# A change to a kernel

A Trainium2 kernel in raw Bass. Each change is traced through the code before it is run; then its result is given, and at the end why.

## The inputs

From the reference program:

~~~python
kernel_name = 'mk_audio_tower_d1_tok_audfeat1024_r4_1b0c00'
~~~

The reference program's inputs, by name, type and shape:

~~~text
x: float32 [16, 375, 256]
L0_tok_W: float32 [256, 768]
L0_tok_b: float32 [256]
L0_attn_Wi: float32 [768, 256]
L0_attn_conv_w: float32 [384, 1, 4]
L0_attn_conv_b: float32 [384]
L0_attn_Wg: float32 [768, 384]
L0_attn_bg: float32 [768]
L0_attn_forget_base: float32 [384]
L0_attn_Wo: float32 [256, 384]
L0_ffn_w1: float32 [1024, 256]
L0_ffn_b1: float32 [1024]
L0_ffn_w2: float32 [256, 1024]
L0_ffn_b2: float32 [256]
~~~

## The kernel

This version passes the check below. Parts that the changes do not touch are left out, as marked.

~~~python
from contextlib import ExitStack
import concourse.bass as bass
from concourse import mybir
ALU = mybir.AluOpType
ACT = mybir.ActivationFunctionType
F32 = mybir.dt.float32
F32R = mybir.dt.float32r
P = 128
NSEQ = 16
T_IN = 375
DIM = 256
SHIFTS = (0, 3, 6)
T = T_IN - SHIFTS[-1]
TP = T + 1
TT = 123
NT = T // TT
KX = DIM // P
HID = 384
KH = HID // P
FF = 1024
KF = FF // P
PART = ((0, 5), (5, 8))
TAPS = 4
NJ = len(SHIFTS) * KX
LN_EPS = 1e-5
BETA_EPS = 1e-6
GATE_C = -8.0
S_CONVW, S_CONVB, S_BG, S_BASE, S_B1 = 0, 12, 15, 21, 24
S_COLS = 32
BANK_FG = (7, 0, 1, 5, 6, 4)
BANK_T2 = (2, 3)
BANK_TOK = (7, 0, 1)
BANK_E = (5, 6, 4, 2, 3, 1, 5, 6)
BANK_T1 = (7, 0)
BANK_U = (7, 0, 1)
BANK_GATE = (2, 3, 4)
BANK_ATT = (5, 6, 4)
BANK_FFN = 2
def need(eng, sem, value):
    if isinstance(value, int) and value <= 0:
        return
    eng.wait_ge(sem, value)
def at(i, k):
    return isinstance(i, int) and i == k
def tower(nc, xT, wtokT, wiT, wgT, woT, w1T, w2T, params, rows, out):
    with ExitStack() as ctx:
        def sb(name, shape, dt=F32):
            return ctx.enter_context(nc.sbuf_tensor(name, shape, dt))
        def sem(name):
            return ctx.enter_context(nc.semaphore(name))
        ps = ctx.enter_context(nc.psum_tensor("ps", [P, 8, 512], F32))
        tok_wh, tok_wl = sb("tok_wh", [P, NJ, DIM], F32R), sb("tok_wl", [P, NJ, DIM], F32R)
        wi_h, wi_l = sb("wi_h", [P, KX, 2 * HID], F32R), sb("wi_l", [P, KX, 2 * HID], F32R)
        wg_h, wg_l = sb("wg_h", [P, KH, 2 * HID], F32R), sb("wg_l", [P, KH, 2 * HID], F32R)
        wo_h, wo_l = sb("wo_h", [P, KH, DIM], F32R), sb("wo_l", [P, KH, DIM], F32R)
        w1_sign = sb("w1_sign", [P, KX, FF], F32R)
        w2_sign = sb("w2_sign", [P, KF, DIM], F32R)
        stage_a, stage_b = sb("stage_a", [P, 2048]), sb("stage_b", [P, 2048])
# ... lines 59 to 63 left out
        decay_c = sb("decay_c", [P, KH])
        sp = sb("sp", [P, 6, KH])
        ident = sb("ident", [P, P])
        ones = sb("ones", [P, P])
        mhalf = sb("mhalf", [P, NT])
        ln_bias = sb("ln_bias", [P, 1])
        x_raw = sb("x_raw", [P, 2, KX, T_IN])
        x_h, x_l = sb("x_h", [P, KX, T_IN], F32R), sb("x_l", [P, KX, T_IN], F32R)
        h = sb("h", [P, 2, NT, DIM])
        outb = sb("outb", [P, 2, NT, DIM])
        ffn_s = sb("ffn_s", [P, NT, DIM])
        xn1, xn2 = sb("xn1", [P, NT, DIM]), sb("xn2", [P, NT, DIM])
# ... lines 76 to 80 left out
        xa_h, xa_l = sb("xa_h", [P, KX, TP], F32R), sb("xa_l", [P, KX, TP], F32R)
# ... lines 82 to 90 left out
        stage_c = g[:, :, :].rearrange("p a b -> p (a b)")[:, 0:KH * 2 * HID]
        g_h, g_l = sb("g_h", [P, KF, T], F32R), sb("g_l", [P, KF, T], F32R)
        in_x = [sem("in_x0"), sem("in_x1")]
        in_tok, in_wi, in_wg, in_wo = sem("in_tok"), sem("in_wi"), sem("in_wg"), sem("in_wo")
        in_w1, in_w2, in_par, in_row = sem("in_w1"), sem("in_w2"), sem("in_par"), sem("in_row")
        out_stored = [sem("out_stored0"), sem("out_stored1")]
        consts_ready, ident_zero, ident_ready, pads_ready = (
            sem("consts_ready"), sem("ident_zero"), sem("ident_ready"), sem("pads_ready"))
        w_hi, w_lo = sem("w_hi"), sem("w_lo")
        sp_step, sp_exp = sem("sp_step"), sem("sp_exp")
        sign_part, signs_ready = sem("sign_part"), sem("signs_ready")
        abs_ready, alpha_sum, alpha_ready = sem("abs_ready"), sem("alpha_sum"), sem("alpha_ready")
        x_hi, x_split = sem("x_hi"), sem("x_split")
        tok_done, h_ready = sem("tok_done"), sem("h_ready")
# ... lines 105 to 107 left out
        xn1_ready, t1_done, xa_hi, xa_lo = sem("xn1_ready"), sem("t1_done"), sem("xa_hi"), sem("xa_lo")
        gi_done = sem("gi_done")
        tap0_ready, taps, u_hi, u_lo = sem("tap0_ready"), sem("taps"), sem("u_hi"), sem("u_lo")
        gate_ready = sem("gate_ready")
        fg_done, tanh_ready = sem("fg_done"), sem("tanh_ready")
# ... lines 113 to 117 left out
        xn2_ready, t2_done, xb_hi, xb_lo = sem("xn2_ready"), sem("t2_done"), sem("xb_hi"), sem("xb_lo")
        ff1_done, g_ready, g_hi, g_lo = sem("ff1_done"), sem("g_ready"), sem("g_hi"), sem("g_lo")
        ffn_done, ffn_scaled, outb_ready, out_ready = (
            sem("ffn_done"), sem("ffn_scaled"), sem("outb_ready"), sem("out_ready"))
        def raw(a):
            return a.bitcast(F32)
        def steps(eng, body):
            for i in (0, 1):
                body(i, i % 2)
            with eng.Fori(1, NSEQ // 2 - 1) as pair:
                body(2 * pair, 0)
                body(2 * pair + 1, 1)
            for i in (NSEQ - 2, NSEQ - 1):
                body(i, i % 2)
        def exists(i):
            return not isinstance(i, int) or 0 <= i < NSEQ
        block = ctx.enter_context(nc.Block())
        @block.sync
        def _(sp_eng):
            def load(n, p):
                need(sp_eng, x_split, n - 1)
                sp_eng.dma_start(x_raw[:, p], xT[n]).then_inc(in_x[p], 16)
            def store(n, p):
                need(sp_eng, out_ready, n + 1)
                sp_eng.dma_start(out[n], outb[0:TT, p]).then_inc(out_stored[p], 16)
            load(0, 0)
            sp_eng.dma_start(stage_a[:, 0:NJ * DIM], wtokT).then_inc(in_tok, 16)
            load(1, 1)
            sp_eng.dma_start(stage_c[:, :], wgT).then_inc(in_wg, 16)
            sp_eng.wait_ge(w_hi, 1)
            sp_eng.wait_ge(w_lo, 1)
            sp_eng.dma_start(stage_a[:, :], w1T).then_inc(in_w1, 16)
            def body(i, p):
                if exists(i + 2):
                    load(i + 2, p)
                if exists(i - 1):
                    store(i - 1, 1 - p)
# ... lines 155 to 159 left out
        def _(pool):
# ... lines 161 to 170 left out
            def split_x(n, p):
                pool.wait_ge(x_hi, n + 1)
                pool.tensor_tensor(x_l[:, :, :], x_raw[:, p], raw(x_h[:, :, :]), ALU.subtract).then_inc(x_split, 1)
            def rsqrt(n, which):
                pool.wait_ge(veps_ready[which], n + 1)
                pool.tensor_tensor(rstd[which][0:TT, :], var_eps[which][0:TT, :], mhalf[0:TT, :],
                                   ALU.pow).then_inc(rstd_ready[which], 1)
            def body(i, p):
                if exists(i + 1):
                    rsqrt(i + 1, 0)
                if exists(i + 2):
                    split_x(i + 2, p)
# ... lines 183 to 188 left out
                if exists(i - 1):
                    finish(i - 1, 1 - p)
            def finish(n, p):
                pool.wait_ge(outb_ready, n + 1)
                pool.wait_ge(ffn_scaled, n + 1)
                pool.tensor_tensor(outb[0:TT, p], outb[0:TT, p], ffn_s[0:TT], ALU.add).then_inc(out_ready, 1)
            split_x(0, 0)
            rsqrt(0, 0)
            split_x(1, 1)
            pool.wait_ge(in_row, 16)
            steps(pool, body)
            finish(NSEQ - 1, (NSEQ - 1) % 2)
        @block.scalar
        def _(act):
            act.dma_start(par[:, :], params).then_inc(in_par, 16)
            act.dma_start(row[:, :, :], rows.partition_broadcast(P)).then_inc(in_row, 16)
            act.dma_start(stage_b[:, 0:KX * 2 * HID], wiT).then_inc(in_wi, 16)
            act.wait_ge(sp_step, 2)
            act.activation(sp[:, 2], sp[:, 1], ACT.Exp, scale=-1.0).then_inc(sp_exp, 1)
            def hi_part(dst, src, arrived):
                act.wait_ge(arrived, 16)
                act.activation(dst, src, ACT.Copy).then_inc(w_hi, 1)
            def x_part(n, p):
                act.wait_ge(in_x[p], 8 * (n - p) + 16)
                need(act, tok_done, 3 * n)
                act.activation(x_h[:, :, :], x_raw[:, p], ACT.Copy).then_inc(x_hi, 1)
            x_part(0, 0)
            hi_part(tok_wh[:, :, :].rearrange("p a b -> p (a b)"), stage_a[:, 0:NJ * DIM], in_tok)
            hi_part(wi_h[:, :, :].rearrange("p a b -> p (a b)"), stage_b[:, 0:KX * 2 * HID], in_wi)
            hi_part(wg_h[:, :, :].rearrange("p a b -> p (a b)"), stage_c[:, :], in_wg)
            def xa_parts(n):
                for c in range(KX):
                    act.wait_ge(t1_done, 2 * n + c + 1)
                    if c == 0:
                        need(act, gi_done, 6 * n)
                    act.activation(xa_h[:, c, 0:T], ps[:, BANK_T1[c], 0:T], ACT.Copy).then_inc(xa_hi, 1)
            def last_tap(n):
                for c in range(KH):
                    act.wait_ge(gi_done, 6 * n + c + 1)
                    if c == 0:
                        need(act, v_ready, n)
                        need(act, u_lo, 3 * n)
                    act.activation(uc[:, c], ps[:, BANK_U[c], 0:T], ACT.Identity,
                                   scale=par[:, S_CONVW + TAPS * c + 3:S_CONVW + TAPS * c + 4],
                                   bias=par[:, S_CONVB + c:S_CONVB + c + 1]).then_inc(tap0_ready, 1)
# ... lines 234 to 239 left out
            def u_parts(n):
                need(act, fg_done, 6 * n)
                for c in range(KH):
                    act.wait_ge(taps, 9 * n + 6 + c + 1)
                    act.activation(u_h[:, c, 0:T], uc[:, c], ACT.Copy).then_inc(u_hi, 1)
# ... lines 245 to 254 left out
            def xb_parts(n):
                for c in range(KX):
                    act.wait_ge(t2_done, 2 * n + c + 1)
                    if c == 0:
                        need(act, ff1_done, 8 * n)
                    act.activation(xb_h[:, c, 0:T], ps[:, BANK_T2[c], 0:T], ACT.Copy).then_inc(xb_hi, 1)
# ... lines 261 to 272 left out
                act.wait_ge(ln_ready, n + 1)
                act.activation(beta[:, :, :], beta[:, :, :], ACT.Exp, scale=0.5).then_inc(beta_ready, 1)
            def ffn_gelu(n, half):
                for c in range(*PART[half]):
                    act.wait_ge(ff1_done, 8 * n + c + 1)
                    if c == PART[half][0]:
                        need(act, g_lo, 2 * n - 1 + half)
                    act.activation(g[:, c], ps[:, BANK_E[c], 0:T], ACT.Gelu, scale=alpha1[:, c:c + 1],
                                   bias=par[:, S_B1 + c:S_B1 + c + 1]).then_inc(g_ready, 1)
            def ffn_hi(n, half):
                a, b = PART[half]
                act.wait_ge(g_ready, 8 * n + b)
                need(act, ffn_done, n)
                act.activation(g_h[:, a:b], g[:, a:b],
                               ACT.Copy).then_inc(g_hi, 1)
            def y_part(n):
                act.wait_ge(y_ready, n + 1)
                need(act, att_done, 3 * n)
                act.activation(y_h[:, :, :], state[:, :, :], ACT.Copy).then_inc(y_hi, 1)
            act.wait_ge(in_par, 16)
            x_part(1, 1)
            xa_parts(0)
            last_tap(0)
            gate_gelu(0, 0)
            u_parts(0)
            act.wait_ge(w_hi, 3)
            act.wait_ge(w_lo, 3)
            act.dma_start(stage_c[:, 0:KH * DIM], woT).then_inc(in_wo, 16)
            act.dma_start(stage_b[:, :], w2T).then_inc(in_w2, 16)
            act.wait_ge(sp_step, 12)
            def body(i, p):
                gates_tanh(i)
                if exists(i - 1):
                    xb_parts(i - 1)
                decays(i)
                if at(i, 1):
                    act.wait_ge(w_lo, 4)
                if at(i, 0):
                    hi_part(wo_h[:, :, :].rearrange("p a b -> p (a b)"), stage_c[:, 0:KH * DIM], in_wo)
                if exists(i - 1):
                    ffn_gelu(i - 1, 0)
                if exists(i + 1):
                    xa_parts(i + 1)
                if exists(i - 1):
                    ffn_hi(i - 1, 0)
                if exists(i - 1):
# ... lines 319 to 327 left out
                    x_part(i + 2, p)
                if exists(i + 1):
                    u_parts(i + 1)
                if at(i, 0):
                    for k, stage in enumerate((stage_a, stage_b)):
                        act.wait_ge(signs_ready, k + 1)
                        act.activation(stage[:, :], stage[:, :], ACT.Abs).then_inc(abs_ready, 1)
                    act.wait_ge(alpha_ready, 2)
            steps(act, body)
            n = NSEQ - 1
            xb_parts(n)
            for half in (0, 1):
                ffn_gelu(n, half)
                ffn_hi(n, half)
        @block.vector
        def _(dve):
            step = [0]
            def sp_op(ins):
                step[0] += 1
                ins.then_inc(sp_step, 1)
                dve.wait_ge(sp_step, step[0])
            dve.wait_ge(in_par, 16)
            base = par[:, S_BASE:S_BASE + KH]
            sp_op(dve.tensor_scalar(sp[:, 0], base, -1.0, None, ALU.mult))
            sp_op(dve.tensor_tensor(sp[:, 1], base, sp[:, 0], ALU.max))
            sp_op(dve.tensor_scalar(half_bg[:, :], par[:, S_BG:S_BG + 2 * KH], 0.5, None, ALU.mult))
            dve.wait_ge(sp_exp, 1)
            sp_op(dve.tensor_scalar(sp[:, 3], sp[:, 2], 2.0, None, ALU.add))
            sp_op(dve.reciprocal(sp[:, 4], sp[:, 3]))
            sp_op(dve.tensor_tensor(sp[:, 2], sp[:, 2], sp[:, 4], ALU.mult))
            sp_op(dve.tensor_tensor(sp[:, 3], sp[:, 2], sp[:, 2], ALU.mult))
            last = 9
            for k in range(last, 0, -1):
                src = sp[:, 4] if k < last else sp[:, 5]
                if k == last:
                    ins = dve.memset(sp[:, 5], 0.0)
                    ins.then_inc(sp_step, 1)
                    step[0] += 1
                    dve.wait_ge(sp_step, step[0])
                sp_op(dve.scalar_tensor_tensor(out=sp[:, 4], in0=src, scalar=1.0 / (2 * k + 1), in1=sp[:, 3],
                                               op0=ALU.add, op1=ALU.mult))
            sp_op(dve.scalar_tensor_tensor(out=sp[:, 4], in0=sp[:, 4], scalar=1.0, in1=sp[:, 2],
                                           op0=ALU.add, op1=ALU.mult))
            sp_op(dve.tensor_scalar(sp[:, 0], base, 0.0, 0.5 * GATE_C, ALU.max, ALU.mult))
            sp_op(dve.scalar_tensor_tensor(out=decay_c[:, :], in0=sp[:, 4], scalar=GATE_C, in1=sp[:, 0],
                                           op0=ALU.mult, op1=ALU.add))
            assert step[0] >= 12
            def lo_part(k, dst, src, hi):
                dve.wait_ge(w_hi, k)
                dve.tensor_tensor(dst, src, raw(hi), ALU.subtract).then_inc(w_lo, 1)
            def flat(a):
                return a[:, :, :].rearrange("p a b -> p (a b)")
            lo_part(1, flat(tok_wl), stage_a[:, 0:NJ * DIM], flat(tok_wh))
            lo_part(2, flat(wi_l), stage_b[:, 0:KX * 2 * HID], flat(wi_h))
            def signs(k, dst, stage, arrived):
                dve.wait_ge(arrived, 16)
                dve.tensor_scalar(dst, stage, 0.0, None, ALU.is_lt).then_inc(sign_part, 1)
                dve.wait_ge(sign_part, k)
                dve.scalar_tensor_tensor(out=dst, in0=stage, scalar=0.0, in1=raw(dst), op0=ALU.is_gt,
                                         op1=ALU.subtract).then_inc(signs_ready, 1)
# ... lines 388 to 412 left out
            def norm(n, p, which, xn, ready, transposed):
                dve.wait_ge(rstd_ready[which], n + 1)
                need(dve, transposed, 2 * n)
                for t in range(NT):
                    dve.tensor_scalar(xn[0:TT, t], h[0:TT, p, t], mean[which][0:TT, t:t + 1],
                                      rstd[which][0:TT, t:t + 1], ALU.subtract, ALU.mult).then_inc(ready, 1)
            def xa_low(n):
                for c in range(KX):
                    dve.wait_ge(xa_hi, 2 * n + c + 1)
                    dve.tensor_tensor(xa_l[:, c, 0:T], ps[:, BANK_T1[c], 0:T], raw(xa_h[:, c, 0:T]),
                                      ALU.subtract).then_inc(xa_lo, 1)
            def conv(n, delays):
                for d in delays:
# ... lines 426 to 434 left out
            def u_low(n):
                for c in range(KH):
                    dve.wait_ge(u_hi, 3 * n + c + 1)
                    dve.tensor_tensor(u_l[:, c, 0:T], uc[:, c], raw(u_h[:, c, 0:T]), ALU.subtract).then_inc(u_lo, 1)
# ... lines 439 to 442 left out
            def xb_low(n):
                for c in range(KX):
                    dve.wait_ge(xb_hi, 2 * n + c + 1)
                    dve.tensor_tensor(xb_l[:, c, 0:T], ps[:, BANK_T2[c], 0:T], raw(xb_h[:, c, 0:T]),
                                      ALU.subtract).then_inc(xb_lo, 1)
            def scale_input(n):
                dve.wait_ge(v_ready, n + 1)
                dve.wait_ge(beta_ready, n + 1)
                dve.tensor_tensor(state[:, :, :], state[:, :, :], beta[:, :, :], ALU.mult).then_inc(xt_ready, 1)
            def recur(n):
                dve.wait_ge(xt_ready, n + 1)
                for c in range(KH):
                    dve.tensor_tensor_scan(state[:, c], decay[:, c], state[:, c], 0.0, ALU.mult,
                                           ALU.add).then_inc(scanned, 1)
            def gated(n, p):
                dve.wait_ge(scanned, 3 * n + 3)
                dve.wait_ge(gate_ready, 3 * n + 3)
                dve.tensor_tensor(state[:, :, :], state[:, :, :], gate[:, p], ALU.mult).then_inc(y_ready, 1)
            def y_low(n):
                dve.wait_ge(y_hi, n + 1)
                dve.tensor_tensor(y_l[:, :, :], state[:, :, :], raw(y_h[:, :, :]), ALU.subtract).then_inc(y_lo, 1)
            def ffn_low(n, half):
                a, b = PART[half]
                dve.wait_ge(g_hi, 2 * n + half + 1)
                dve.tensor_tensor(g_l[:, a:b], g[:, a:b], raw(g_h[:, a:b]), ALU.subtract).then_inc(g_lo, 1)
            def add_att(n, p):
                for t in range(NT):
                    dve.wait_ge(att_done, 3 * n + t + 1)
                    dve.tensor_tensor(h[0:TT, p, t], h[0:TT, p, t], ps[0:TT, BANK_ATT[t], 0:DIM],
                                      ALU.add).then_inc(h2_ready, 1)
                for t in range(NT):
                    dve.wait_ge(h2_ready, 3 * n + t + 1)
                    dve.bn_stats(stats[1][0:TT, t], h[0:TT, p, t]).then_inc(bn_ready[1], 1)
                moments(n, 1)
            def scale_ffn(n):
                dve.wait_ge(ffn_done, n + 1)
                need(dve, out_ready, n)
                prod = ps[0:TT, BANK_FFN:BANK_FFN + 2].rearrange("p b n -> p (b n)")
                for t in range(NT):
                    ins = dve.tensor_tensor(ffn_s[0:TT, t], prod[:, t * DIM:(t + 1) * DIM], alpha2[0:TT, :],
                                            ALU.mult)
                ins.then_inc(ffn_scaled, 1)
            dve.wait_ge(in_row, 16)
            add_tok(0, 0)
            norm(0, 0, 0, xn1, xn1_ready, t1_done)
            xa_low(0)
            lo_part(3, flat(wg_l), stage_c[:, :], flat(wg_h))
            conv(0, (1, 2, 3))
            u_low(0)
            def body(i, p):
                if at(i, 0):
                    signs(1, flat(w1_sign), stage_a[:, :], in_w1)
                input_term(i)
                if exists(i - 1):
                    xb_low(i - 1)
                if exists(i + 1):
                    add_tok(i + 1, 1 - p)
                scale_input(i)
                if exists(i + 1):
                    norm(i + 1, 1 - p, 0, xn1, xn1_ready, t1_done)
                recur(i)
                if exists(i + 1):
                    xa_low(i + 1)
                gated(i, p)
                if exists(i - 1):
                    ffn_low(i - 1, 0)
                if at(i, 0):
                    lo_part(4, flat(wo_l), stage_c[:, 0:KH * DIM], flat(wo_h))
                y_low(i)
                if exists(i + 1):
                    conv(i + 1, (1,))
                if exists(i - 1):
                    ffn_low(i - 1, 1)
                if exists(i + 1):
                    conv(i + 1, (2, 3))
                    u_low(i + 1)
                if at(i, 0):
                    signs(2, flat(w2_sign), stage_b[:, :], in_w2)
                add_att(i, p)
                norm(i, p, 1, xn2, xn2_ready, t2_done)
                if exists(i - 1):
                    scale_ffn(i - 1)
                if at(i, 0):
                    dve.wait_ge(alpha_sum, 1)
                    dve.tensor_scalar(alpha1[:, :], ps[:, 2, 0:2 * KF:2], 1.0 / DIM, None,
                                      ALU.mult).then_inc(alpha_ready, 1)
                    dve.wait_ge(alpha_sum, 2)
                    dve.tensor_scalar(alpha2[:, :], ps[:, 3, 0:DIM], 1.0 / FF, None, ALU.mult).then_inc(alpha_ready, 1)
            steps(dve, body)
            n = NSEQ - 1
            xb_low(n)
            ffn_low(n, 0)
            ffn_low(n, 1)
            scale_ffn(n)
        @block.tensor
        def _(pe):
            def split_product(acc, pairs, first=True, last=True):
                for k, (a, b) in enumerate(pairs):
                    ins = pe.matmul(acc, a, b, start=(first and k == 0), stop=(last and k == len(pairs) - 1))
                return ins
            def A(n):
                pe.wait_ge(x_split, n + 1)
                for t in range(NT):
                    need(pe, tanh_ready, 6 * (n - 1) + t + 1)
                    pairs = []
                    for j in range(NJ):
                        f0 = t * TT + SHIFTS[j // KX]
# ... lines 550 to 552 left out
            def transposes(n, xn, ready, banks, done):
                for t in range(NT):
                    pe.wait_ge(ready, 3 * n + t + 1)
                    for c in range(KX):
                        ins = pe.transpose(ps[:, banks[c], t * TT:(t + 1) * TT], xn[0:TT, t, c * P:(c + 1) * P],
                                           ident[0:TT, 0:TT])
                        if t == NT - 1:
                            ins.then_inc(done, 1)
            def B(n, prev):
                for m in range(2 * KH):
                    held = {2: 5, 3: 3, 4: 4, 5: 2}
                    if exists(prev) and m in held:
                        pe.wait_ge(g_ready, 8 * prev + held[m] + 1)
                    if at(n, 1) and m in (2, 5):
                        pe.wait_ge(tanh_ready, m + 1)
                    bank = BANK_U[m] if m < KH else BANK_GATE[m - KH]
                    f0 = HID + m * P if m < KH else (m - KH) * P
                    for k in range(KX):
                        wh, wl = wi_h[:, k, f0:f0 + P], wi_l[:, k, f0:f0 + P]
                        if m == 0:
                            pe.wait_ge(xa_lo, 2 * n + k + 1)
                        ins = split_product(ps[:, bank, 0:TP], [(wh, xa_h[:, k]), (wl, xa_h[:, k]), (wh, xa_l[:, k])],
                                            k == 0, k == KX - 1)
                    ins.then_inc(gi_done, 1)
            def C(n):
                for m in range(2 * KH):
                    if m >= KH:
                        need(pe, h2_ready, 3 * (n - 1) + (m - KH) + 1)
                    for k in range(KH):
                        wh, wl = wg_h[:, k, m * P:(m + 1) * P], wg_l[:, k, m * P:(m + 1) * P]
                        if m == 0:
                            pe.wait_ge(u_lo, 3 * n + k + 1)
# ... lines 585 to 587 left out
            def D(n, prev):
                pe.wait_ge(y_lo, n + 1)
                for t in range(NT):
# ... lines 591 to 595 left out
                    for k in range(KH):
                        yh, yl = (y[:, k, t * TT:(t + 1) * TT] for y in (y_h, y_l))
                        pairs += [(yh, wo_h[:, k]), (yh, wo_l[:, k]), (yl, wo_h[:, k])]
                    split_product(ps[0:TT, BANK_ATT[t], 0:DIM], pairs).then_inc(att_done, 1)
            def E(n, half):
                for c in range(*PART[half]):
                    if c == 0:
                        pe.wait_ge(xb_lo, 2 * n + 2)
                    if c < 3 and exists(n + 1):
                        pe.wait_ge(tanh_ready, 6 * (n + 1) + 4 + c)
                    if c >= 6:
                        pe.wait_ge(g_ready, 8 * n + c - 5)
                    pairs = []
                    for k in range(KX):
                        w = w1_sign[:, k, c * P:(c + 1) * P]
                        pairs += [(w, xb_h[:, k]), (w, xb_l[:, k])]
                    split_product(ps[:, BANK_E[c], 0:TP], pairs).then_inc(ff1_done, 1)
            def F(n):
                pe.wait_ge(g_lo, 2 * n + 2)
                if exists(n + 2):
                    pe.wait_ge(gate_ready, 3 * (n + 2) + 2)
                prod = ps[0:TT, BANK_FFN:BANK_FFN + 2].rearrange("p b n -> p (b n)")
                for t in range(NT):
                    pairs = []
                    for c in range(KF):
                        pairs += [(gp[:, c, t * TT:(t + 1) * TT], w2_sign[:, c]) for gp in (g_h, g_l)]
                    ins = split_product(prod[:, t * DIM:(t + 1) * DIM], pairs)
                ins.then_inc(ffn_done, 1)
            pe.wait_ge(w_lo, 1)
            A(0)
            pe.wait_ge(ident_ready, 1)
            transposes(0, xn1, xn1_ready, BANK_T1, t1_done)
            pe.wait_ge(w_lo, 2)
            pe.wait_ge(pads_ready, 6)
            B(0, -1)
            pe.wait_ge(w_lo, 3)
            def body(i, p):
                C(i)
                if exists(i - 1):
                    need(pe, ffn_scaled, i - 1)
                    if at(i, 1):
                        pe.wait_ge(alpha_ready, 2)
                    transposes(i - 1, xn2, xn2_ready, BANK_T2, t2_done)
                if exists(i + 1):
                    A(i + 1)
                if exists(i - 1):
                    E(i - 1, 0)
                if exists(i + 1):
                    transposes(i + 1, xn1, xn1_ready, BANK_T1, t1_done)
                if exists(i - 1):
                    E(i - 1, 1)
                if exists(i + 1):
                    B(i + 1, i - 1)
                if at(i, 0):
                    pe.wait_ge(w_lo, 4)
                D(i, i - 1)
                if exists(i - 1):
                    F(i - 1)
                if at(i, 0):
                    pe.wait_ge(gate_ready, 5)
                    pe.wait_ge(consts_ready, 3)
                    for c in range(KF):
                        if c == 0:
                            pe.wait_ge(abs_ready, 1)
                        for k in range(KX):
                            ins = pe.matmul(ps[:, 2, 2 * c:2 * c + 2],
# ... lines 662 to 665 left out
                    for c in range(KF):
                        ins = pe.matmul(ps[:, 3, 0:DIM], ones[:, :], stage_b[:, c * DIM:(c + 1) * DIM],
                                        start=(c == 0), stop=(c == KF - 1))
                    ins.then_inc(alpha_sum, 1)
            steps(pe, body)
            n = NSEQ - 1
            need(pe, ffn_scaled, n)
            transposes(n, xn2, xn2_ready, BANK_T2, t2_done)
            E(n, 0)
            E(n, 1)
            F(n)
def chunked(a, k):
    import numpy as np
    return np.ascontiguousarray(a.reshape(k, P, a.shape[1]).transpose(1, 0, 2).reshape(P, k * a.shape[1]))
def kernel(x, L0_tok_W, L0_tok_b, L0_attn_Wi, L0_attn_conv_w, L0_attn_conv_b, L0_attn_Wg, L0_attn_bg,
# ... lines 681 to 700 left out
    args = [nc.dram_tensor(name, a.shape, F32, kind="ExternalInput").ap() for name, a in arrays.items()]
    out = nc.dram_tensor("out", (NSEQ, T, DIM), F32, kind="ExternalOutput").ap()
# ... lines 703 to 706 left out
~~~

## The check

Each version is built for the chip and then run in the instruction-level simulator with its race detector on. The run must end, and the outputs must be finite and agree with the reference within bounds. A version can fail by a data race, a semaphore race, a deadlock, NaN or inf, wrong values, a read of memory that it has not written, or a refusal by the build. The simulator fills memory that was never written with NaN and refuses most reads of bytes that still belong to an earlier tile.

## Change 1, to the kernel above

~~~diff
--- before.py
+++ after.py
@@ -20,6 +20,7 @@
 FF = 1024
 KF = FF // P
 PART = ((0, 5), (5, 8))
+LAST_PART = ((0, 3), (3, 6), (6, 8))
 TAPS = 4
 NJ = len(SHIFTS) * KX
 LN_EPS = 1e-5
@@ -27,11 +28,13 @@
 GATE_C = -8.0
 S_CONVW, S_CONVB, S_BG, S_BASE, S_B1 = 0, 12, 15, 21, 24
 S_COLS = 32
+SP_STEPS = 20
 BANK_FG = (7, 0, 1, 5, 6, 4)
 BANK_T2 = (2, 3)
 BANK_TOK = (7, 0, 1)
 BANK_E = (5, 6, 4, 2, 3, 1, 5, 6)
 BANK_T1 = (7, 0)
+BANK_T1_FIRST = (5, 6)
 BANK_U = (7, 0, 1)
 BANK_GATE = (2, 3, 4)
 BANK_ATT = (5, 6, 4)
@@ -40,6 +43,8 @@
     if isinstance(value, int) and value <= 0:
         return
     eng.wait_ge(sem, value)
+def parts(n):
+    return LAST_PART if at(n, NSEQ - 1) else PART
 def at(i, k):
     return isinstance(i, int) and i == k
 def tower(nc, xT, wtokT, wiT, wgT, woT, w1T, w2T, params, rows, out):
@@ -67,6 +72,7 @@
         ones = sb("ones", [P, P])
         mhalf = sb("mhalf", [P, NT])
         ln_bias = sb("ln_bias", [P, 1])
+        tok_raw = stage_a[:, 0:NJ * DIM].rearrange("p (j o) -> p j o", j=NJ)
         x_raw = sb("x_raw", [P, 2, KX, T_IN])
         x_h, x_l = sb("x_h", [P, KX, T_IN], F32R), sb("x_l", [P, KX, T_IN], F32R)
         h = sb("h", [P, 2, NT, DIM])
@@ -91,7 +97,8 @@
         stage_c = g[:, :, :].rearrange("p a b -> p (a b)")[:, 0:KH * 2 * HID]
         g_h, g_l = sb("g_h", [P, KF, T], F32R), sb("g_l", [P, KF, T], F32R)
         in_x = [sem("in_x0"), sem("in_x1")]
-        in_tok, in_wi, in_wg, in_wo = sem("in_tok"), sem("in_wi"), sem("in_wg"), sem("in_wo")
+        in_tok = [sem("in_tok0"), sem("in_tok1")]
+        in_wi, in_wg, in_wo = sem("in_wi"), sem("in_wg"), sem("in_wo")
         in_w1, in_w2, in_par, in_row = sem("in_w1"), sem("in_w2"), sem("in_par"), sem("in_row")
         out_stored = [sem("out_stored0"), sem("out_stored1")]
         consts_ready, ident_zero, ident_ready, pads_ready = (
@@ -141,11 +148,14 @@
                 need(sp_eng, out_ready, n + 1)
                 sp_eng.dma_start(out[n], outb[0:TT, p]).then_inc(out_stored[p], 16)
             load(0, 0)
-            sp_eng.dma_start(stage_a[:, 0:NJ * DIM], wtokT).then_inc(in_tok, 16)
+            for k in (0, 1):
+                cols = slice(k * NJ // 2 * DIM, (k + 1) * NJ // 2 * DIM)
+                sp_eng.dma_start(stage_a[:, cols], wtokT[:, cols]).then_inc(in_tok[k], 16)
+            sp_eng.dma_start(stage_b[:, 0:KX * 2 * HID], wiT).then_inc(in_wi, 16)
             load(1, 1)
             sp_eng.dma_start(stage_c[:, :], wgT).then_inc(in_wg, 16)
-            sp_eng.wait_ge(w_hi, 1)
-            sp_eng.wait_ge(w_lo, 1)
+            sp_eng.wait_ge(w_hi, 2)
+            sp_eng.wait_ge(w_lo, 2)
             sp_eng.dma_start(stage_a[:, :], w1T).then_inc(in_w1, 16)
             def body(i, p):
                 if exists(i + 2):
@@ -176,7 +186,7 @@
                 pool.tensor_tensor(rstd[which][0:TT, :], var_eps[which][0:TT, :], mhalf[0:TT, :],
                                    ALU.pow).then_inc(rstd_ready[which], 1)
             def body(i, p):
-                if exists(i + 1):
+                if exists(i + 1) and not at(i, 0):
                     rsqrt(i + 1, 0)
                 if exists(i + 2):
                     split_x(i + 2, p)
@@ -193,16 +203,15 @@
                 pool.wait_ge(ffn_scaled, n + 1)
                 pool.tensor_tensor(outb[0:TT, p], outb[0:TT, p], ffn_s[0:TT], ALU.add).then_inc(out_ready, 1)
             split_x(0, 0)
+            split_x(1, 1)
             rsqrt(0, 0)
-            split_x(1, 1)
+            rsqrt(1, 0)
             pool.wait_ge(in_row, 16)
             steps(pool, body)
-            finish(NSEQ - 1, (NSEQ - 1) % 2)
         @block.scalar
         def _(act):
             act.dma_start(par[:, :], params).then_inc(in_par, 16)
             act.dma_start(row[:, :, :], rows.partition_broadcast(P)).then_inc(in_row, 16)
-            act.dma_start(stage_b[:, 0:KX * 2 * HID], wiT).then_inc(in_wi, 16)
             act.wait_ge(sp_step, 2)
             act.activation(sp[:, 2], sp[:, 1], ACT.Exp, scale=-1.0).then_inc(sp_exp, 1)
             def hi_part(dst, src, arrived):
@@ -213,15 +222,17 @@
                 need(act, tok_done, 3 * n)
                 act.activation(x_h[:, :, :], x_raw[:, p], ACT.Copy).then_inc(x_hi, 1)
             x_part(0, 0)
-            hi_part(tok_wh[:, :, :].rearrange("p a b -> p (a b)"), stage_a[:, 0:NJ * DIM], in_tok)
+            for k in (0, 1):
+                js = slice(k * NJ // 2, (k + 1) * NJ // 2)
+                hi_part(tok_wh[:, js], tok_raw[:, js], in_tok[k])
             hi_part(wi_h[:, :, :].rearrange("p a b -> p (a b)"), stage_b[:, 0:KX * 2 * HID], in_wi)
             hi_part(wg_h[:, :, :].rearrange("p a b -> p (a b)"), stage_c[:, :], in_wg)
-            def xa_parts(n):
+            def xa_parts(n, banks):
                 for c in range(KX):
                     act.wait_ge(t1_done, 2 * n + c + 1)
                     if c == 0:
                         need(act, gi_done, 6 * n)
-                    act.activation(xa_h[:, c, 0:T], ps[:, BANK_T1[c], 0:T], ACT.Copy).then_inc(xa_hi, 1)
+                    act.activation(xa_h[:, c, 0:T], ps[:, banks[c], 0:T], ACT.Copy).then_inc(xa_hi, 1)
             def last_tap(n):
                 for c in range(KH):
                     act.wait_ge(gi_done, 6 * n + c + 1)
@@ -273,14 +284,14 @@
                 act.wait_ge(ln_ready, n + 1)
                 act.activation(beta[:, :, :], beta[:, :, :], ACT.Exp, scale=0.5).then_inc(beta_ready, 1)
             def ffn_gelu(n, half):
-                for c in range(*PART[half]):
+                for c in range(*parts(n)[half]):
                     act.wait_ge(ff1_done, 8 * n + c + 1)
-                    if c == PART[half][0]:
-                        need(act, g_lo, 2 * n - 1 + half)
+                    if c == parts(n)[half][0]:
+                        need(act, g_lo, 2 * n if at(n, NSEQ - 1) else 2 * n - 1 + half)
                     act.activation(g[:, c], ps[:, BANK_E[c], 0:T], ACT.Gelu, scale=alpha1[:, c:c + 1],
                                    bias=par[:, S_B1 + c:S_B1 + c + 1]).then_inc(g_ready, 1)
             def ffn_hi(n, half):
-                a, b = PART[half]
+                a, b = parts(n)[half]
                 act.wait_ge(g_ready, 8 * n + b)
                 need(act, ffn_done, n)
                 act.activation(g_h[:, a:b], g[:, a:b],
@@ -291,28 +302,33 @@
                 act.activation(y_h[:, :, :], state[:, :, :], ACT.Copy).then_inc(y_hi, 1)
             act.wait_ge(in_par, 16)
             x_part(1, 1)
-            xa_parts(0)
+            xa_parts(0, BANK_T1)
+            act.wait_ge(w_hi, 4)
+            act.wait_ge(w_lo, 4)
+            act.dma_start(stage_c[:, 0:KH * DIM], woT).then_inc(in_wo, 16)
+            act.dma_start(stage_b[:, :], w2T).then_inc(in_w2, 16)
             last_tap(0)
             gate_gelu(0, 0)
+            xa_parts(1, BANK_T1_FIRST)
             u_parts(0)
-            act.wait_ge(w_hi, 3)
-            act.wait_ge(w_lo, 3)
-            act.dma_start(stage_c[:, 0:KH * DIM], woT).then_inc(in_wo, 16)
-            act.dma_start(stage_b[:, :], w2T).then_inc(in_w2, 16)
-            act.wait_ge(sp_step, 12)
+            act.wait_ge(sp_step, SP_STEPS)
+            for k, stage in enumerate((stage_a, stage_b)):
+                act.wait_ge(signs_ready, k + 1)
+                act.activation(stage[:, :], stage[:, :], ACT.Abs).then_inc(abs_ready, 1)
             def body(i, p):
                 gates_tanh(i)
                 if exists(i - 1):
                     xb_parts(i - 1)
                 decays(i)
                 if at(i, 1):
-                    act.wait_ge(w_lo, 4)
+                    act.wait_ge(w_lo, 5)
+                    act.wait_ge(alpha_ready, 2)
                 if at(i, 0):
                     hi_part(wo_h[:, :, :].rearrange("p a b -> p (a b)"), stage_c[:, 0:KH * DIM], in_wo)
                 if exists(i - 1):
                     ffn_gelu(i - 1, 0)
-                if exists(i + 1):
-                    xa_parts(i + 1)
+                if exists(i + 1) and not at(i, 0):
+                    xa_parts(i + 1, BANK_T1)
                 if exists(i - 1):
                     ffn_hi(i - 1, 0)
                 if exists(i - 1):
@@ -328,17 +344,12 @@
                     x_part(i + 2, p)
                 if exists(i + 1):
                     u_parts(i + 1)
-                if at(i, 0):
-                    for k, stage in enumerate((stage_a, stage_b)):
-                        act.wait_ge(signs_ready, k + 1)
-                        act.activation(stage[:, :], stage[:, :], ACT.Abs).then_inc(abs_ready, 1)
-                    act.wait_ge(alpha_ready, 2)
             steps(act, body)
             n = NSEQ - 1
             xb_parts(n)
-            for half in (0, 1):
-                ffn_gelu(n, half)
-                ffn_hi(n, half)
+            for part in range(len(parts(n))):
+                ffn_gelu(n, part)
+                ffn_hi(n, part)
         @block.vector
         def _(dve):
             step = [0]
@@ -351,34 +362,37 @@
             sp_op(dve.tensor_scalar(sp[:, 0], base, -1.0, None, ALU.mult))
             sp_op(dve.tensor_tensor(sp[:, 1], base, sp[:, 0], ALU.max))
             sp_op(dve.tensor_scalar(half_bg[:, :], par[:, S_BG:S_BG + 2 * KH], 0.5, None, ALU.mult))
-            dve.wait_ge(sp_exp, 1)
-            sp_op(dve.tensor_scalar(sp[:, 3], sp[:, 2], 2.0, None, ALU.add))
-            sp_op(dve.reciprocal(sp[:, 4], sp[:, 3]))
-            sp_op(dve.tensor_tensor(sp[:, 2], sp[:, 2], sp[:, 4], ALU.mult))
-            sp_op(dve.tensor_tensor(sp[:, 3], sp[:, 2], sp[:, 2], ALU.mult))
-            last = 9
-            for k in range(last, 0, -1):
-                src = sp[:, 4] if k < last else sp[:, 5]
-                if k == last:
-                    ins = dve.memset(sp[:, 5], 0.0)
-                    ins.then_inc(sp_step, 1)
-                    step[0] += 1
-                    dve.wait_ge(sp_step, step[0])
-                sp_op(dve.scalar_tensor_tensor(out=sp[:, 4], in0=src, scalar=1.0 / (2 * k + 1), in1=sp[:, 3],
+            def softplus():
+                dve.wait_ge(sp_exp, 1)
+                sp_op(dve.tensor_scalar(sp[:, 3], sp[:, 2], 2.0, None, ALU.add))
+                sp_op(dve.reciprocal(sp[:, 4], sp[:, 3]))
+                sp_op(dve.tensor_tensor(sp[:, 2], sp[:, 2], sp[:, 4], ALU.mult))
+                sp_op(dve.tensor_tensor(sp[:, 3], sp[:, 2], sp[:, 2], ALU.mult))
+                last = 9
+                for k in range(last, 0, -1):
+                    src = sp[:, 4] if k < last else sp[:, 5]
+                    if k == last:
+                        ins = dve.memset(sp[:, 5], 0.0)
+                        ins.then_inc(sp_step, 1)
+                        step[0] += 1
+                        dve.wait_ge(sp_step, step[0])
+                    sp_op(dve.scalar_tensor_tensor(out=sp[:, 4], in0=src, scalar=1.0 / (2 * k + 1), in1=sp[:, 3],
+                                                   op0=ALU.add, op1=ALU.mult))
+                sp_op(dve.scalar_tensor_tensor(out=sp[:, 4], in0=sp[:, 4], scalar=1.0, in1=sp[:, 2],
                                                op0=ALU.add, op1=ALU.mult))
-            sp_op(dve.scalar_tensor_tensor(out=sp[:, 4], in0=sp[:, 4], scalar=1.0, in1=sp[:, 2],
-                                           op0=ALU.add, op1=ALU.mult))
-            sp_op(dve.tensor_scalar(sp[:, 0], base, 0.0, 0.5 * GATE_C, ALU.max, ALU.mult))
-            sp_op(dve.scalar_tensor_tensor(out=decay_c[:, :], in0=sp[:, 4], scalar=GATE_C, in1=sp[:, 0],
-                                           op0=ALU.mult, op1=ALU.add))
-            assert step[0] >= 12
+                sp_op(dve.tensor_scalar(sp[:, 0], base, 0.0, 0.5 * GATE_C, ALU.max, ALU.mult))
+                sp_op(dve.scalar_tensor_tensor(out=decay_c[:, :], in0=sp[:, 4], scalar=GATE_C, in1=sp[:, 0],
+                                               op0=ALU.mult, op1=ALU.add))
+                assert step[0] == SP_STEPS
             def lo_part(k, dst, src, hi):
                 dve.wait_ge(w_hi, k)
                 dve.tensor_tensor(dst, src, raw(hi), ALU.subtract).then_inc(w_lo, 1)
             def flat(a):
                 return a[:, :, :].rearrange("p a b -> p (a b)")
-            lo_part(1, flat(tok_wl), stage_a[:, 0:NJ * DIM], flat(tok_wh))
-            lo_part(2, flat(wi_l), stage_b[:, 0:KX * 2 * HID], flat(wi_h))
+            for k in (0, 1):
+                js = slice(k * NJ // 2, (k + 1) * NJ // 2)
+                lo_part(k + 1, tok_wl[:, js], tok_raw[:, js], tok_wh[:, js])
+            lo_part(3, flat(wi_l), stage_b[:, 0:KX * 2 * HID], flat(wi_h))
             def signs(k, dst, stage, arrived):
                 dve.wait_ge(arrived, 16)
                 dve.tensor_scalar(dst, stage, 0.0, None, ALU.is_lt).then_inc(sign_part, 1)
@@ -416,10 +430,10 @@
                 for t in range(NT):
                     dve.tensor_scalar(xn[0:TT, t], h[0:TT, p, t], mean[which][0:TT, t:t + 1],
                                       rstd[which][0:TT, t:t + 1], ALU.subtract, ALU.mult).then_inc(ready, 1)
-            def xa_low(n):
+            def xa_low(n, banks):
                 for c in range(KX):
                     dve.wait_ge(xa_hi, 2 * n + c + 1)
-                    dve.tensor_tensor(xa_l[:, c, 0:T], ps[:, BANK_T1[c], 0:T], raw(xa_h[:, c, 0:T]),
+                    dve.tensor_tensor(xa_l[:, c, 0:T], ps[:, banks[c], 0:T], raw(xa_h[:, c, 0:T]),
                                       ALU.subtract).then_inc(xa_lo, 1)
             def conv(n, delays):
                 for d in delays:
@@ -462,7 +476,7 @@
                 dve.wait_ge(y_hi, n + 1)
                 dve.tensor_tensor(y_l[:, :, :], state[:, :, :], raw(y_h[:, :, :]), ALU.subtract).then_inc(y_lo, 1)
             def ffn_low(n, half):
-                a, b = PART[half]
+                a, b = parts(n)[half]
                 dve.wait_ge(g_hi, 2 * n + half + 1)
                 dve.tensor_tensor(g_l[:, a:b], g[:, a:b], raw(g_h[:, a:b]), ALU.subtract).then_inc(g_lo, 1)
             def add_att(n, p):
@@ -485,55 +499,63 @@
             dve.wait_ge(in_row, 16)
             add_tok(0, 0)
             norm(0, 0, 0, xn1, xn1_ready, t1_done)
-            xa_low(0)
-            lo_part(3, flat(wg_l), stage_c[:, :], flat(wg_h))
+            lo_part(4, flat(wg_l), stage_c[:, :], flat(wg_h))
+            add_tok(1, 1)
+            softplus()
+            xa_low(0, BANK_T1)
+            norm(1, 1, 0, xn1, xn1_ready, t1_done)
             conv(0, (1, 2, 3))
             u_low(0)
+            xa_low(1, BANK_T1_FIRST)
+            signs(1, flat(w1_sign), stage_a[:, :], in_w1)
+            signs(2, flat(w2_sign), stage_b[:, :], in_w2)
             def body(i, p):
-                if at(i, 0):
-                    signs(1, flat(w1_sign), stage_a[:, :], in_w1)
                 input_term(i)
-                if exists(i - 1):
-                    xb_low(i - 1)
-                if exists(i + 1):
-                    add_tok(i + 1, 1 - p)
-                scale_input(i)
-                if exists(i + 1):
-                    norm(i + 1, 1 - p, 0, xn1, xn1_ready, t1_done)
-                recur(i)
-                if exists(i + 1):
-                    xa_low(i + 1)
-                gated(i, p)
-                if exists(i - 1):
-                    ffn_low(i - 1, 0)
-                if at(i, 0):
-                    lo_part(4, flat(wo_l), stage_c[:, 0:KH * DIM], flat(wo_h))
-                y_low(i)
-                if exists(i + 1):
-                    conv(i + 1, (1,))
-                if exists(i - 1):
-                    ffn_low(i - 1, 1)
-                if exists(i + 1):
-                    conv(i + 1, (2, 3))
-                    u_low(i + 1)
-                if at(i, 0):
-                    signs(2, flat(w2_sign), stage_b[:, :], in_w2)
-                add_att(i, p)
-                norm(i, p, 1, xn2, xn2_ready, t2_done)
-                if exists(i - 1):
-                    scale_ffn(i - 1)
                 if at(i, 0):
                     dve.wait_ge(alpha_sum, 1)
                     dve.tensor_scalar(alpha1[:, :], ps[:, 2, 0:2 * KF:2], 1.0 / DIM, None,
                                       ALU.mult).then_inc(alpha_ready, 1)
                     dve.wait_ge(alpha_sum, 2)
                     dve.tensor_scalar(alpha2[:, :], ps[:, 3, 0:DIM], 1.0 / FF, None, ALU.mult).then_inc(alpha_ready, 1)
+                if exists(i - 1):
+                    xb_low(i - 1)
+                if exists(i + 1) and not at(i, 0):
+                    add_tok(i + 1, 1 - p)
+                scale_input(i)
+                if exists(i + 1) and not at(i, 0):
+                    norm(i + 1, 1 - p, 0, xn1, xn1_ready, t1_done)
+                recur(i)
+                if exists(i + 1) and not at(i, 0):
+                    xa_low(i + 1, BANK_T1)
+                gated(i, p)
+                if exists(i - 1):
+                    ffn_low(i - 1, 0)
+                if at(i, 0):
+                    lo_part(5, flat(wo_l), stage_c[:, 0:KH * DIM], flat(wo_h))
+                y_low(i)
+                if exists(i + 1):
+                    conv(i + 1, (1,))
+                if exists(i - 1):
+                    ffn_low(i - 1, 1)
+                if exists(i + 1):
+                    conv(i + 1, (2, 3))
+                    u_low(i + 1)
+                if at(i, NSEQ - 1):
+                    scale_ffn(i - 1)
+                add_att(i, p)
+                norm(i, p, 1, xn2, xn2_ready, t2_done)
+                if exists(i - 1) and not at(i, NSEQ - 1):
+                    scale_ffn(i - 1)
             steps(dve, body)
             n = NSEQ - 1
             xb_low(n)
-            ffn_low(n, 0)
-            ffn_low(n, 1)
+            for part in range(len(parts(n))):
+                ffn_low(n, part)
             scale_ffn(n)
+            dve.wait_ge(outb_ready, n + 1)
+            dve.wait_ge(ffn_scaled, n + 1)
+            p = n % 2
+            dve.tensor_tensor(outb[0:TT, p], outb[0:TT, p], ffn_s[0:TT], ALU.add).then_inc(out_ready, 1)
         @block.tensor
         def _(pe):
             def split_product(acc, pairs, first=True, last=True):
@@ -543,7 +565,10 @@
             def A(n):
                 pe.wait_ge(x_split, n + 1)
                 for t in range(NT):
-                    need(pe, tanh_ready, 6 * (n - 1) + t + 1)
+                    if at(n, 1):
+                        pe.wait_ge(h_ready, t + 1)
+                    else:
+                        need(pe, tanh_ready, 6 * (n - 1) + t + 1)
                     pairs = []
                     for j in range(NJ):
                         f0 = t * TT + SHIFTS[j // KX]
@@ -563,8 +588,12 @@
                     held = {2: 5, 3: 3, 4: 4, 5: 2}
                     if exists(prev) and m in held:
                         pe.wait_ge(g_ready, 8 * prev + held[m] + 1)
-                    if at(n, 1) and m in (2, 5):
+                    if at(n, 0) and m == 2:
+                        pe.wait_ge(h_ready, 6)
+                    if at(n, 1) and m in (0, 1, 2, 5):
                         pe.wait_ge(tanh_ready, m + 1)
+                    if at(n, 1) and m == 3:
+                        pe.wait_ge(alpha_ready, 2)
                     bank = BANK_U[m] if m < KH else BANK_GATE[m - KH]
                     f0 = HID + m * P if m < KH else (m - KH) * P
                     for k in range(KX):
@@ -578,6 +607,8 @@
                 for m in range(2 * KH):
                     if m >= KH:
                         need(pe, h2_ready, 3 * (n - 1) + (m - KH) + 1)
+                    if at(n, 0) and m == KH:
+                        pe.wait_ge(xa_lo, 4)
                     for k in range(KH):
                         wh, wl = wg_h[:, k, m * P:(m + 1) * P], wg_l[:, k, m * P:(m + 1) * P]
                         if m == 0:
@@ -598,7 +629,7 @@
                         pairs += [(yh, wo_h[:, k]), (yh, wo_l[:, k]), (yl, wo_h[:, k])]
                     split_product(ps[0:TT, BANK_ATT[t], 0:DIM], pairs).then_inc(att_done, 1)
             def E(n, half):
-                for c in range(*PART[half]):
+                for c in range(*parts(n)[half]):
                     if c == 0:
                         pe.wait_ge(xb_lo, 2 * n + 2)
                     if c < 3 and exists(n + 1):
@@ -611,48 +642,34 @@
                         pairs += [(w, xb_h[:, k]), (w, xb_l[:, k])]
                     split_product(ps[:, BANK_E[c], 0:TP], pairs).then_inc(ff1_done, 1)
             def F(n):
-                pe.wait_ge(g_lo, 2 * n + 2)
                 if exists(n + 2):
                     pe.wait_ge(gate_ready, 3 * (n + 2) + 2)
+                if at(n, NSEQ - 1):
+                    pe.wait_ge(g_ready, 8 * n + 5)
                 prod = ps[0:TT, BANK_FFN:BANK_FFN + 2].rearrange("p b n -> p (b n)")
                 for t in range(NT):
-                    pairs = []
-                    for c in range(KF):
-                        pairs += [(gp[:, c, t * TT:(t + 1) * TT], w2_sign[:, c]) for gp in (g_h, g_l)]
-                    ins = split_product(prod[:, t * DIM:(t + 1) * DIM], pairs)
+                    for k, (a, b) in enumerate(parts(n)):
+                        if t == 0:
+                            pe.wait_ge(g_lo, 2 * n + k + 1)
+                        pairs = [(gp[:, c, t * TT:(t + 1) * TT], w2_sign[:, c])
+                                 for c in range(a, b) for gp in (g_h, g_l)]
+                        ins = split_product(prod[:, t * DIM:(t + 1) * DIM], pairs, a == 0, b == KF)
                 ins.then_inc(ffn_done, 1)
-            pe.wait_ge(w_lo, 1)
+            pe.wait_ge(w_lo, 2)
             A(0)
+            A(1)
             pe.wait_ge(ident_ready, 1)
+            pe.wait_ge(h_ready, 5)
             transposes(0, xn1, xn1_ready, BANK_T1, t1_done)
-            pe.wait_ge(w_lo, 2)
+            pe.wait_ge(w_lo, 3)
             pe.wait_ge(pads_ready, 6)
             B(0, -1)
-            pe.wait_ge(w_lo, 3)
+            transposes(1, xn1, xn1_ready, BANK_T1_FIRST, t1_done)
+            pe.wait_ge(w_lo, 4)
             def body(i, p):
                 C(i)
-                if exists(i - 1):
-                    need(pe, ffn_scaled, i - 1)
-                    if at(i, 1):
-                        pe.wait_ge(alpha_ready, 2)
-                    transposes(i - 1, xn2, xn2_ready, BANK_T2, t2_done)
-                if exists(i + 1):
-                    A(i + 1)
-                if exists(i - 1):
-                    E(i - 1, 0)
-                if exists(i + 1):
-                    transposes(i + 1, xn1, xn1_ready, BANK_T1, t1_done)
-                if exists(i - 1):
-                    E(i - 1, 1)
-                if exists(i + 1):
-                    B(i + 1, i - 1)
                 if at(i, 0):
-                    pe.wait_ge(w_lo, 4)
-                D(i, i - 1)
-                if exists(i - 1):
-                    F(i - 1)
-                if at(i, 0):
-                    pe.wait_ge(gate_ready, 5)
+                    pe.wait_ge(gate_ready, 2)
                     pe.wait_ge(consts_ready, 3)
                     for c in range(KF):
                         if c == 0:
@@ -667,12 +684,32 @@
                         ins = pe.matmul(ps[:, 3, 0:DIM], ones[:, :], stage_b[:, c * DIM:(c + 1) * DIM],
                                         start=(c == 0), stop=(c == KF - 1))
                     ins.then_inc(alpha_sum, 1)
+                if exists(i - 1):
+                    need(pe, ffn_scaled, i - 1)
+                    transposes(i - 1, xn2, xn2_ready, BANK_T2, t2_done)
+                if exists(i + 1) and not at(i, 0):
+                    A(i + 1)
+                if exists(i - 1):
+                    E(i - 1, 0)
+                if exists(i + 1) and not at(i, 0):
+                    transposes(i + 1, xn1, xn1_ready, BANK_T1, t1_done)
+                if exists(i - 1):
+                    E(i - 1, 1)
+                if exists(i + 1):
+                    B(i + 1, i - 1)
+                if at(i, 0):
+                    pe.wait_ge(w_lo, 5)
+                if at(i, NSEQ - 1):
+                    F(i - 1)
+                D(i, i - 1)
+                if exists(i - 1) and not at(i, NSEQ - 1):
+                    F(i - 1)
             steps(pe, body)
             n = NSEQ - 1
             need(pe, ffn_scaled, n)
             transposes(n, xn2, xn2_ready, BANK_T2, t2_done)
-            E(n, 0)
-            E(n, 1)
+            for part in range(len(parts(n))):
+                E(n, part)
             F(n)
 def chunked(a, k):
     import numpy as np
~~~

### Trace

1. The diff, in its order.
   - New constants `LAST_PART`, `SP_STEPS = 20`, `BANK_T1_FIRST = (5, 6)`, and `parts(n)`.
   - `tok_raw` is a 3-D view of stage_a. `in_tok` becomes two semaphores. The sync queue loads the token weights in halves, then wiT. w1T waits for `w_hi`/`w_lo` 2.
   - Pool: `rsqrt(1, 0)` is hoisted and the last `finish` removed.
   - Act: split hi parts, banks passed to `xa_parts`, woT/w2T issued earlier, `xa_parts(1, ...)` hoisted, Abs before the loop, three parts for the last gelu.
   - Vector: `softplus()` later, `add_tok(1, 1)`, norm(1), `xa_low(1)` and both signs hoisted, alpha moved after `input_term(0)`, `scale_ffn(14)` before `add_att(15)`, final add on this engine.
   - Tensor: A(1) and transposes(1) hoisted, new waits in A, B, C and F, alpha matmuls after C(0), F(14) before D(15).

2. Staging slices. `k * NJ // 2 * DIM` with NJ=6 gives 0, 768, 1536. The js slices are 0:3 and 3:6, the same columns. `w_hi` order on Act: tok 1, 2, wi 3, wg 4, wo 5. `w_lo` runs 1, 2, 3, 4, 5 with the matching `lo_part(k...)`. stage_a is overwritten by w1T after 2/2, stage_b by w2T and stage_c by woT after 4/4. Every reader is counted.

3. `sp_step`: 3 before softplus, then 4, the memset, 9 in the loop, 1 and 2, a total of 20. The assert holds, and Act's `SP_STEPS` wait covers decay_c. `sp_exp` needs only step 2, issued before the late softplus, so no cycle arises.

4. Does the prologue deadlock? A(1) needs `x_split` 2, from x_part(1), which needs `tok_done` 3 from A(0). Transposes(0) waits for `h_ready` 5. The vector queue reaches add_tok(1) after norm(0) and lo_part(4), whose `w_hi` 4 comes before x_part(1) on Act. Act's `w_lo` 4 after xa_parts(0) comes from a vector instruction ahead of xa_low(0). Norm(1) waits for `t1_done` 2, from transposes(0). Transposes(1) follows B(0) and wants `xn1_ready` 4 to 6. Conv(0) needs last_tap(0), which stands before xa_parts(1) on Act; u_parts(0) after it needs `t1_done` 4, and norm(1) precedes conv(0). The chain advances.

5. PSUM in the prologue. A(1) rewrites banks 7, 0, 1 after `h_ready` t+1. The body of add_tok is left out; one increment per tile matches `tok_done` 3 per sequence and the waits 5 and 6. Transposes(0) into 7 and 0 waits for 5, and B(0) at m=2 into bank 1 waits for 6. B(0) m=0 and m=1 into 7 and 0 follow `xa_lo` 1 and 2. Transposes(1) uses banks 5 and 6, first uses both. C(0) at m=3 writes bank 5 and waits for `xa_lo` 4, which closes both banks.

6. xa_h and xa_l for sequence 1: `need(act, gi_done, 6)` holds xa_parts(1) until B(0) has read both. xa_low(1) waits for `xa_hi` 3 and 4, later still. `uc` and u_h are not touched by the hoist.

7. B(1) no longer follows A(1) and transposes(1) in body 0, which had protected banks 7 and 0. C(0) leaves fg results there. The added `m in (0, 1, 2, 5)` wait asks for `tanh_ready` 1, 2, 3, 6, matching BANK_FG[0], [1], [2], [5] = 7, 0, 1, 4. Covered.

8. Alpha. Act's Abs waits for `signs_ready` 1 and 2; both signs are issued before the vector loop, and in_w2 was issued by Act earlier. PE runs C(0), waits for `gate_ready` 2, then writes banks 2 and 3. Vector needs `alpha_sum` after input_term(0), and PE reaches those matmuls without needing later vector work in the printed lines. B(1) at m=3 (bank 2) waits for `alpha_ready` 2, before m=4 (bank 3). Act waits for `alpha_ready` 2 in body 1 before ffn_gelu(0, 0) uses alpha1. `w_lo` 5 there also protects g, which aliases stage_c.

9. Removed wait: `gate_ready` 5 at the end of body 0. Does transposes(0, xn2) overwrite banks 2 and 3 while gate_gelu(1) reads them? Before it, C(1) waits for `u_lo` 4 to 6, hence for u_parts(1) on Act. Gate_gelu's place in the Act body is left out, though in the prologue it precedes u_parts. D(0) also writes bank 4 at t=2, where B(1) put gate block 2, and its omitted waits must cover that read. The transposes also wait for `xn2_ready`, downstream of D(0). Nothing printed shows the read outstanding; a residual risk stays.

10. Steady state, say i=6. Banks passed are still BANK_T1. F(5) now waits for `gate_ready` 23 first, then `g_lo` 11 before c=0..4 and 12 before c=5..7, only at t=0. Flags: start only when a==0 and k==0, stop only when b==KF. Tile t=1 starts in bank 2 after t=0's group has ended, so clearing the bits of the bank loses no open sum. The Trainium skill (PSUM) states the conflict for two groups open at once in a bank × quadrant that both start.

11. i=15. F(14) runs before D(15), with exists(16) false and no B(16), so neither the gate wait nor the held waits apply. Bank 2 and 3 hold E(14) blocks c=3, 4. `g_lo` 29 requires `g_hi` 29, and ffn_hi(14, 0) waits for `g_ready` 8·14+5, so both blocks have been read. The gates of 15 in those banks were covered by F(13) with `gate_ready` 47. Vector issues ffn_low(14, 1) before scale_ffn(14), and F(14) does not need D(15): no cycle.

12. Tail n=15, parts (0,3), (3,6), (6,8). The gelu waits for `g_lo` 30 = 15·2. `g_hi` and `g_lo` become 31, 32, 33, equal to 2n+half+1 and F's 2n+k+1. ffn_hi waits for `g_ready` 123, 126, 128. E c=6, 7 wait for `g_ready` 121 and 122, the readers of banks 5 and 6. F(15) waits for 125, so banks 2 and 3 are free.

13. Final add on vector: outb and ffn_s are SBUF, legal there. It waits for `outb_ready` 16 and `ffn_scaled` 16. scale_ffn(15) needed `out_ready` 15, so Pool's last increment is ordered before this engine's 16th, and the store waits for 16. ffn_s is read after its own semaphore, as the Trainium skill (VectorE) demands for a same-engine read after write.

14. rstd[0]: rsqrt(1, 0) waits for `veps_ready[0]` 2, produced by add_tok(1) after norm(0) in the vector's order. Body 0 skips every hoisted call on all engines: rsqrt, add_tok, norm, xa_low, xa_parts, A, transposes. Counts for i=1 stay 3n and 2n.

15. Weighing: no fault is found. The riskiest access is transposes(0, xn2) into banks 2 and 3 without `gate_ready` 5, held by `pe.wait_ge(ready, 3 * n + t + 1)` downstream of D(0), and by `u_lo`. The next is B(1), closed by `m in (0, 1, 2, 5)`. The forecast is a pass.

Verdict before the run: it passes the check (chance of passing: 84 in 100).

### Result

The version passed the check.

## Why change 1 passed

A near version failed with a data race:

~~~text
PsumBankConflict: PSUM bank conflict (core 0): PE WRITE(ps) and the earlier Activation READ(ps) both use PSUM bank 2, partitions 0-31, and nothing orders them: the earlier instruction is Activation instruction #599 and engine PE is only synchronized with Activation instructions through #598.
Prior Instruction I-921 : ACT Activation wait:S[g_lo]>=30 out=[dt.float32@g_set+1107:[[2952, 128], [1, 369]]] in=[dt.float32@ps_set+1024:[[4096, 128], [1, 369]], dt.float32@par_set+27:[[32, 128], [1, 1]], dt.float32@alpha1_set+3:[[8, 128], [1, 1]], 0] func=ActivationFunctionType.Gelu  update:S[g_ready]++1
[cut]
~~~

From that version to this one:

~~~diff
--- before.py
+++ after.py
@@ -645,4 +645,6 @@
                 if exists(n + 2):
                     pe.wait_ge(gate_ready, 3 * (n + 2) + 2)
+                if at(n, NSEQ - 1):
+                    pe.wait_ge(g_ready, 8 * n + 5)
                 prod = ps[0:TT, BANK_FFN:BANK_FFN + 2].rearrange("p b n -> p (b n)")
                 for t in range(NT):
~~~

`F(15)` is the place where the change could most easily break. `LAST_PART` splits the last step into (0, 3), (3, 6), (6, 8). `F` now waits for `g_lo` part by part inside tile t=0. `BANK_E` puts E's c=3 in bank 2 and c=4 in bank 3, the two banks of `prod`. The first part's `g_lo` 31 covers only c=0..2. `pe.wait_ge(g_ready, 8 * n + 5)`, that is 125, makes PE wait until the gelus of c=0..4 have read their banks.

The near version lacks exactly that wait. Its message names a Gelu reading `ps_set+1024` with `par_set+27` (24+3) and `alpha1_set+3`, waiting for `g_lo` 30. That is c=3 of sequence 15 in bank 2. The PE write is likely the first matmul of F(15), since PE is ordered only through Activation #598, likely `ffn_hi(15, 0)`, just ahead of that gelu. In other sequences `PART` starts with (0, 5), so the first `g_lo` wait, 2n+1, already covers both banks. The kernel before the change waited for `g_lo` 2n+2.

The message supplies the checker's rule. The Trainium skill (PSUM) states the same for two engines on one bank and quadrant, as a hardware error.

The trace in hindsight. Step 12 decided it: after recounting parts, `g_hi`, `g_lo` and the 121, 122 and 125 waits, it closes banks 2 and 3 for F(15), the exact hazard of the near version. Step 15 ranks `transposes(0, xn2)` as riskiest; the near run shows that F(15)'s banks needed an explicit line. Steps 5, 8 and 9 rest partly on left-out lines: `add_tok`'s increments, `gate_gelu`'s place, and D's omitted waits. The pass settles step 9's doubt about the dropped `gate_ready` 5 for the simulator only; a chip was not run.

To carry over. When a consumer's one wait on a whole stage is split into waits per part, check each PSUM bank that the consumer writes against the latest part whose readers still use that bank, and recount for any step with its own partition of the work.
